# A change to a kernel

A Trainium2 kernel in Tile. Each change is traced through the code before it is run; then its result is given, and at the end why.

## The inputs

From the reference program:

~~~python
kernel_name = 'mk_adj_preln_d1_adj_768_a9e594'
def setup_inputs(seed: int = 0):
    np.random.seed(seed)
    _w = jnp.asarray
    def _rec_inputs():
        import jax
        import jax.numpy as jnp
        _gk = jax.random.key(seed)
        x = -0.0004039 + 1 * jax.random.normal(jax.random.fold_in(_gk, 1), (128, 64, 768), jnp.float32)
        _a = jax.random.bernoulli(jax.random.fold_in(_gk, 2), 0.0625, (128, 64, 64))
        _a = jnp.logical_or(_a, jnp.swapaxes(_a, -1, -2))
        _a = jnp.logical_or(_a, jnp.eye(64, dtype=bool))
        _af = _a.astype(jnp.float32)
        adj = _af
        return x, adj
    x, adj = _rec_inputs()
    def _L0_gnn_setup():
        import jax, jax.numpy as jnp
        import numpy as np
        B, S, H, L = (32, 512, 768, 2)
        def _layer_norm(z, a, b, eps=0.001):
            mu = jnp.mean(z, axis=-1, keepdims=True)
            sigma = jnp.std(z, axis=-1, keepdims=True, ddof=1)
            return (z - mu) / (sigma + eps) * a + b
        key = jax.random.key(seed)
        ks = jax.random.split(key, 6)
        hidden_state = jax.random.normal(ks[0], (B, S, H), dtype=jnp.float32)
        adjacency_matrix = (jax.random.uniform(ks[1], (B, S, S)) < 0.2).astype(jnp.float32)
        W_left = 0.05 * jax.random.normal(ks[2], (L, H, H), dtype=jnp.float32)
        W_right = 0.05 * jax.random.normal(ks[3], (L, H, H), dtype=jnp.float32)
        W_lin = 0.05 * jax.random.normal(ks[4], (L, H, H), dtype=jnp.float32)
        b_lin = jnp.zeros((L, H), dtype=jnp.float32)
        ln_a = jnp.ones((L, H), dtype=jnp.float32)
        ln_b = jnp.zeros((L, H), dtype=jnp.float32)
        return {'hidden_state': hidden_state, 'adjacency_matrix': adjacency_matrix, 'W_left': W_left, 'W_right': W_right, 'W_lin': W_lin, 'b_lin': b_lin, 'ln_a': ln_a, 'ln_b': ln_b}
    _L0_gnn_all = _L0_gnn_setup()
    _L0_gnn_in = {k: v for k, v in _L0_gnn_all.items() if k in ('W_left', 'W_right', 'W_lin', 'b_lin', 'ln_a', 'ln_b', )}
    del _L0_gnn_all
    return {
        "x": x,
        "adj": adj,
        "L0_gnn_W_left": _L0_gnn_in["W_left"],
        "L0_gnn_W_right": _L0_gnn_in["W_right"],
        "L0_gnn_W_lin": _L0_gnn_in["W_lin"],
        "L0_gnn_b_lin": _L0_gnn_in["b_lin"],
        "L0_gnn_ln_a": _L0_gnn_in["ln_a"],
        "L0_gnn_ln_b": _L0_gnn_in["ln_b"],
    }
~~~

## The kernel

This version passes the check below.

~~~python
import math
from collections import deque
from contextlib import ExitStack
import concourse.bass as bass
import concourse.tile as tile
from concourse import mybir
from concourse._compat import with_exitstack
from concourse.masks import make_identity
F32 = mybir.dt.float32
I32 = mybir.dt.int32
AF = mybir.ActivationFunctionType
ALU = mybir.AluOpType
@with_exitstack
def kernel_body(
    ctx: ExitStack,
    tc: tile.TileContext,
    x: bass.AP,
    adj2: bass.AP,
    w_left: bass.AP,
    w_right: bass.AP,
    w_lin: bass.AP,
    b_lin: bass.AP,
    ln_a: bass.AP,
    ln_b: bass.AP,
    out: bass.AP,
):
    nc = tc.nc
    B, S, H = x.shape
    L = w_lin.shape[0]
    P = 128
    C = H // P
    HH = H // 2
    K2 = 2
    D = K2 * P
    PAIR = P // S
    Q = 4
    T = Q * P
    TH = T // 2
    NB = B * S // T
    assert L == 2 and PAIR == 2 and C == 3 * K2 and TH == D
    EPS_IN, EPS_LN, EPS_ATT = 1e-5, 1e-3, 1e-10
    ISTEMPER = 1.0 / math.sqrt(H)
    const = ctx.enter_context(tc.tile_pool(name="const", bufs=1))
    wpool = ctx.enter_context(tc.tile_pool(name="weights", bufs=1))
    big = ctx.enter_context(tc.tile_pool(name="big", bufs=2))
    stat = ctx.enter_context(tc.tile_pool(name="stat", bufs=4))
    dram = ctx.enter_context(tc.tile_pool(name="dram", bufs=1, space=bass.MemoryType.DRAM))
    ps_st = ctx.enter_context(tc.tile_pool(name="ps_st", bufs=1, space=bass.MemoryType.PSUM))
    ps_aux = ctx.enter_context(tc.tile_pool(name="ps_aux", bufs=2, space=bass.MemoryType.PSUM))
    ctx.enter_context(tc.manual_schedule())
    NBB = T // S
    adj_t = adj2.rearrange("(n h s) j k i -> n h j s (k i)", h=PAIR, s=Q)
    plan = {}
    idle = deque()
    none = [None]
    def put(slot, *fs):
        plan.setdefault(slot, []).extend(fs)
    def put_all(slot, fs, step=1):
        for f in fs:
            if f is not None:
                put(slot, f)
            slot += step
        return slot
    def run(slot):
        if slot in plan:
            for f in plan.pop(slot):
                f()
        elif idle:
            f = idle.popleft()
            if f is not None:
                f()
    SRC = {"l": w_left, "r": w_right, "n": w_lin}
    RAW = {9: (2, 1), 8: (0, 1), 13: (2, 0), 12: (1, 1), 3: (0, 2), 10: (1, 2), 11: (0, 0), 6: (1, 0), 14: (2, 2)}
    W_SUMS = ((9, "+", 9, 8), (5, "+", 8, 13), (8, "+", 8, 12), (0, "+", 8, 13), (4, "+", 3, 10),
              (11, "+", 11, 13), (1, "+", 4, 11), (7, "+", 6, 10), (6, "-", 12, 6), (12, "-", 14, 12),
              (12, "-", 12, 9), (6, "+", 6, 5), (2, "-", 9, 14), (10, "-", 14, 10), (10, "-", 10, 9),
              (3, "+", 3, 11), (7, "+", 7, 3))
    T_SUMS = (("ta", "+", "B0", "B2"), ("u1", "-", "B3", "B2"), ("u2", "-", "u1", "B0"), ("u0", "-", "B5", "B4"),
              ("u3", "-", "B1", "u0"), ("td", "+", "B3", "B4"), ("tb", "-", "B5", "B1"), ("te", "-", "B0", "u3"),
              ("tc", "+", "B1", "u2"), ("tg", "+", "B2", "B4"), ("tf", "+", "B3", "B5"))
    ORDER = ((8, "X", "ta", "+2"), (5, "Z", "u1", "-0+2"), (0, "X", "u2", "+3"), (1, "Y", "u3", "-3"),
             (12, "X", "B3", "-5"), (6, "V", "B0", "-2"), (2, "X", "td", "-4"), (4, "Y", "tb", "+1"),
             (10, "X", "B4", "+0-2"), (7, "V", "B1", "+3"), (3, "X", "u0", "+1-3"), (11, "Y", "te", "+0"),
             (13, "V", "tc", "-1"), (9, "Z", "tg", "+4"), (14, "V", "tf", "+5"))
    FIRST = {0: ("X", 8), 1: ("Z", 5), 3: ("Y", 1), 5: ("V", 6), 9: ("V", 7), 12: ("V", 13)}
    W = {}
    def load_w(l, kind):
        v = SRC[kind][l].rearrange("(c p) o -> p c o", p=P)
        t = W[l, kind] = [wpool.tile([P, K2, D], F32, name=f"w_{kind}_{s}") for s in range(len(ORDER))]
        for s, (i, j) in RAW.items():
            nc.sync.dma_start(t[s], v[:, j * K2:(j + 1) * K2, i * D:(i + 1) * D])
    def centre(l):
        t = W[l, "n"]
        for j in range(3):
            blocks = [s for s, (_, jj) in RAW.items() if jj == j]
            m = stat.tile([P, 3, K2], F32, name="wm", bufs=2)
            def means(blocks=blocks, m=m):
                for n, s in enumerate(blocks):
                    nc.vector.reduce_sum(m[:, n], t[s], axis=mybir.AxisListType.X)
                nc.vector.tensor_add(m[:, 0], m[:, 0], m[:, 1])
                nc.vector.tensor_add(m[:, 0], m[:, 0], m[:, 2])
                nc.vector.tensor_scalar_mul(m[:, 0], m[:, 0], 1.0 / H)
            idle.extend(none * (12 if j == 0 else 2))
            idle.append(means)
            for s in blocks:
                idle.extend(none * 3)
                idle.append(lambda s=s, m=m: nc.gpsimd.tensor_sub(
                    t[s], t[s], m[:, 0].unsqueeze(2).to_broadcast([P, K2, D])))
    def added(eng, o, sign, a, b):
        (eng.tensor_add if sign == "+" else eng.tensor_sub)(o, a, b)
    def sums_w(l, kind, eng):
        t = W[l, kind]
        return [lambda o=o, s=s, a=a, b=b: added(eng, t[o], s, t[a], t[b]) for o, s, a, b in W_SUMS]
    def later(fs, apart):
        for f in fs:
            idle.extend(none * apart)
            idle.append(f)
    HT, TS = {}, {}
    cols = []
    def tokens_of(key):
        ht = HT[key]
        r = {f"B{2 * j + t}": ht[:, j * K2:(j + 1) * K2, t * TH:(t + 1) * TH] for j in range(3) for t in range(2)}
        r.update(TS.get(key, {}))
        return r
    def sums_t(key, eng=nc.gpsimd):
        ts = TS[key] = {}
        def one(o, s, m, n):
            t = big.tile([P, K2, TH], F32, name="ts", bufs=13)
            b = tokens_of(key)
            added(eng, t, s, b[m], b[n])
            ts[o] = t
        return [lambda x=x: one(*x) for x in T_SUMS]
    def put_sums_t(key, first, step, base):
        fs = sums_t(key)
        put_all(first, fs[:5], step)
        for f, s in zip(fs[5:], (21, 22, 23, 24, 25, 27)):
            put(max(base + s, first + 5 * step), f)
    def read(p, to, i, seen):
        what = ORDER[i][3]
        for n in range(0, len(what), 2):
            sign, o = what[n], int(what[n + 1])
            if o not in seen:
                seen.add(o)
                nc.scalar.activation(to(o), p, AF.Copy, scale=1.0 if sign == "+" else -1.0)
            else:
                added(nc.vector, to(o), sign, to(o), p)
    def column(name, src):
        t = const.tile([P, C], F32, name=name)
        nc.sync.dma_start(t, src.rearrange("(c p) -> p c", p=P))
        return t
    KEPT = [[dram.tile([P, C, T], F32, name=f"h{l}_{u}") for u in range(NB)] for l in range(L)]
    ROWS = [dram.tile([NBB, S, H], F32, name=f"z_{u}") for u in range(NB)]
    ATT = [[dram.tile([P, Q, S], F32, name=f"att{l}_{u}") for u in range(NB)] for l in range(L)]
    ident = const.tile([P, P], F32, name="ident")
    make_identity(nc, ident)
    eps_in = const.tile([P, 1], F32, name="eps_in")
    nc.gpsimd.memset(eps_in, EPS_IN)
    floor = const.tile([P, 1], F32, name="floor")
    nc.gpsimd.memset(floor, 1e-30)
    diff = const.tile([P, S], I32, name="diff")
    tri = const.tile([P, 2, S], F32, name="tri")
    for h in range(PAIR):
        r = slice(h * S, (h + 1) * S)
        nc.gpsimd.iota(diff[r], pattern=[[-1, S]], base=0, channel_multiplier=1)
    nc.vector.tensor_scalar(tri[:, 0, :], diff, 0.0, None, op0=ALU.is_le)
    nc.vector.tensor_scalar(tri[:, 1, :], diff, 0.0, None, op0=ALU.is_gt)
    def mean_var(mv, halves):
        st = stat.tile([P, 2, 6], F32, name="st")
        for n in range(2):
            nc.vector.bn_stats(st[:, n, :], halves[n])
        nc.vector.bn_aggr(mv, st)
    XR = {}
    def load_rows(l, u, pool, engines=(nc.sync, nc.sync)):
        XR[l, u] = []
        if (l, u) == (0, 0):
            rows = x.rearrange("(n k h) s f -> n k (h s) f", k=Q, h=PAIR)
            for g in range(2):
                t = pool.tile([P, 2, H], F32, name="x", bufs=2)
                for k in range(2):
                    engines[k].dma_start(t[:, k, :], rows[0, 2 * g + k])
                    XR[l, u].append(t[:, k, :])
            return
        for g in range(2):
            t = pool.tile([P, 2, H], F32, name="x", bufs=2)
            for a in range(4):
                i = 4 * g + a
                src = x[u * NBB + i] if l == 0 else ROWS[u][i]
                nc.sync.dma_start(t[a * 32:(a + 1) * 32], src.rearrange("(k j) h -> j k h", k=2))
            XR[l, u].extend([t[:, 0, :], t[:, 1, :]])
    def load_h(which, l, u):
        ht = HT[which, l, u] = big.tile([P, C, T], F32, name="ht")
        nc.sync.dma_start(ht, KEPT[l][u])
    def affine(which, l, u, step=1):
        def part(c0):
            for c in range(c0, c0 + step):
                ht = HT[which, l, u][:, c, :]
                nc.scalar.activation(ht, ht, AF.Relu, bias=cols[1][:, c:c + 1], scale=cols[0][:, c:c + 1])
        return [lambda c=c: part(c) for c in range(0, C if l else 0, step)]
    def transpose_rows(l, u, pool):
        key, xr, todo = (1, l, u), XR[l, u], []
        if l == 0:
            mv = stat.tile([P, Q, 2], F32, name="mv0", bufs=2)
            sd = stat.tile([P, Q], F32, name="sd0", bufs=2)
            rs = stat.tile([P, Q], F32, name="rs0", bufs=2)
            nb = stat.tile([P, Q], F32, name="nb0", bufs=2)
            def scale(q0, q1):
                nc.scalar.activation(sd[:, q0:q1], mv[:, q0:q1, 1], AF.Sqrt, bias=eps_in)
                nc.vector.reciprocal(rs[:, q0:q1], sd[:, q0:q1])
                nc.vector.scalar_tensor_tensor(nb[:, q0:q1], mv[:, q0:q1, 0], -1.0, rs[:, q0:q1],
                                               op0=ALU.mult, op1=ALU.mult)
            def norm(q):
                nc.scalar.activation(xr[q], xr[q], AF.Relu, bias=nb[:, q:q + 1], scale=rs[:, q:q + 1])
            stats = [lambda q=q: mean_var(mv[:, q, :], [xr[q][:, :HH], xr[q][:, HH:]]) for q in range(Q)]
            norms = [lambda q=q: norm(q) for q in range(Q)]
            if u:
                for f in stats + [lambda: scale(0, Q)] + norms:
                    todo.extend([f, None])
            else:
                scales = [lambda q=q: scale(q, q + 1) for q in range(Q)]
                todo.append(stats[0])
                for q in range(Q):
                    todo.extend(stats[q + 1:q + 2] + [scales[q], norms[q]])
        if (l, u) == (0, 0):
            ht = HT[key] = big.tile([P, C, T], F32, name="ht")
            def turn(c0):
                p = ps_aux.tile([P, 2, T], F32, name="aux")
                for c in range(2):
                    for q in range(Q):
                        nc.tensor.transpose(p[:, c, q * P:(q + 1) * P],
                                            xr[q][:, (c0 + c) * P:(c0 + c + 1) * P], ident)
                for c in range(2):
                    nc.scalar.copy(ht[:, c0 + c, :].rearrange("p (a g s) -> p g a s", a=4, g=2),
                                   p[:, c].rearrange("p (g a s) -> p g a s", a=4, g=2))
            for c in range(0, C, 2):
                todo.append(lambda c=c: turn(c))
            todo.append(lambda: nc.sync.dma_start(KEPT[l][u], ht))
            return todo
        xb = pool.tile([P, H // 32, Q, 32], F32, name="xb", bufs=1)
        def store():
            to = KEPT[l][u].rearrange("(b i) c t -> i c b t", b=4)
            for a in range(4):
                nc.sync.dma_start(to[:, :, :, a * P:(a + 1) * P],
                                  xb[a * 32:(a + 1) * 32].rearrange("i (c b) q j -> i c b (q j)", b=4))
        for q in range(Q):
            todo.append(lambda q=q: nc.vector.transpose(
                xb[:, :, q, :], xr[q].rearrange("p (b j) -> p b j", j=32)))
            todo.append(None)
        todo.append(store)
        return todo
    def pass_one(l, aside):
        with tc.tile_pool(name=f"one{l}", bufs=2, reuse_waits="tile") as sp:
            ADJ, CHAIN, M = {}, {}, {}
            def load_adj(u):
                ADJ[u] = sp.tile([P, Q, 2, S], F32, name="adj")
                for h in range(PAIR):
                    nc.sync.dma_start(ADJ[u][h * S:(h + 1) * S].rearrange("p s k i -> p s (k i)"), adj_t[u, h])
            def softmax(u):
                return [lambda: next(CHAIN[u], None)] * 7
            def prepare(u):
                todo = transpose_rows(l, u, sp)
                todo.append(lambda: load_h(1, l, u))
                if u + 1 < NB:
                    todo.append(lambda: load_rows(l, u + 1, sp))
                todo.extend(softmax(u - 2) if u > 1 else [])
                todo.append(lambda: load_adj(u))
                todo.extend(none * ((9 if u > 1 else 15) if l else 0))
                return todo + affine(1, l, u)
            def project(u, k, just):
                b, w = lambda: tokens_of((1, l, u)), W[l, "lr"[k]]
                bank, seen = {}, set()
                for i, (at, t, _) in ((i, (o[1], o[2], o[3])) for i, o in enumerate(ORDER)):
                    new = i in FIRST
                    if new:
                        bank[at] = ps_st.tile([P, 2 * TH], F32, name=at)
                    p = bank[at].rearrange("p (g t) -> p g t", g=2)
                    for g in range(2):
                        for c in range(K2):
                            nc.tensor.matmul(p[:, g], w[ORDER[i][0]][:, c, g * P:(g + 1) * P], b()[t][:, c, :],
                                             start=(new and g == c == 0), stop=(c == K2 - 1), skip_group_check=True)
                        if g == 0:
                            run(30 * k + 2 * i)
                    if i == 0 and k == 0:
                        if u:
                            scores(u - 1)
                        M[u] = sp.tile([P, C, NBB, 2, S], F32, name="m", bufs=1)
                    read(p.rearrange("p g (b s) -> p g b s", s=S),
                         lambda o: M[u][:, o // 2 * K2:(o // 2 + 1) * K2, o % 2 * 4:o % 2 * 4 + 4, k, :], i, seen)
                    for f in just.get(i, ()):
                        f()
                    run(30 * k + 2 * i + 1)
            def scores(u):
                ht, m, adj = HT[1, l, u], M[u], ADJ[u]
                p = ps_aux.tile([P, 2, T], F32, name="aux")[:, 0].rearrange("p (q m) -> p q m", q=Q)
                for q in range(Q):
                    for c in range(C):
                        for h in range(PAIR):
                            b = q * PAIR + h
                            nc.tensor.matmul(p[h * S:(h + 1) * S, q, :], ht[:, c, b * S:(b + 1) * S],
                                             m[:, c, b].rearrange("p k j -> p (k j)"),
                                             start=(c == 0), stop=(c == C - 1))
                def chain():
                    wm = sp.tile([P, Q, 2, S], F32, name="wm", bufs=1)
                    for k in range(2):
                        nc.gpsimd.tensor_tensor(wm[:, :, k], adj[:, :, 1 - k],
                                                tri[:, k].unsqueeze(1).to_broadcast([P, Q, S]), op=ALU.mult)
                    yield
                    flat = wm.rearrange("p q k j -> p (q k j)")
                    nc.vector.tensor_tensor(flat, p.rearrange("p q m -> p (q m)"), flat, op=ALU.mult)
                    yield
                    v = adj[:, :, 0, :]
                    nc.vector.tensor_add(v, wm[:, :, 0], wm[:, :, 1])
                    yield
                    nc.scalar.activation(v, v, AF.Exp, scale=ISTEMPER)
                    yield
                    nc.vector.tensor_mul(v, v, adj[:, :, 1, :])
                    s = stat.tile([P, Q], F32, name="s", bufs=2)
                    nc.vector.reduce_sum(s, v, axis=mybir.AxisListType.X)
                    yield
                    nc.vector.tensor_scalar_add(s, s, EPS_ATT)
                    nc.vector.reciprocal(s, s)
                    nc.vector.tensor_tensor(v, v, s.unsqueeze(2).to_broadcast([P, Q, S]), op=ALU.mult)
                    yield
                    at = flat[:, :Q * S].rearrange("p (g q i) -> p g q i", g=2, q=Q)
                    nc.vector.transpose(at.rearrange("p g q i -> p q g i"),
                                        v.rearrange("p q (g j) -> p q g j", g=2))
                    to = ATT[l][u].rearrange("(b g j) q (h i) -> b h g j q i", b=2, g=2, h=2)
                    for a in range(4):
                        for g in range(2):
                            nc.sync.dma_start(to[a // 2, a % 2, g], at[a * 32:(a + 1) * 32, g])
                CHAIN[u] = chain()
            just = {}
            if l == 0:
                load_rows(0, 0, sp, (nc.sync, nc.scalar))
                warm = stat.tile([P, 1], F32, name="warm", bufs=1)
                nc.scalar.activation(warm, eps_in, AF.Sqrt)
                load_w(0, "l")
                load_w(0, "r")
                for f in transpose_rows(0, 0, sp):
                    if f:
                        f()
                t, w = deque(sums_t((1, 0, 0), nc.vector)), deque(sums_w(0, "l", nc.vector))
                needs = ("twww", "t", "wt", "ttwww", "wwww", "w", "tw", "t", "ww", "ww", "", "t", "t", "t", "t")
                for i, what in enumerate(needs):
                    for f in [(t if c == "t" else w).popleft() for c in what]:
                        if i < 3:
                            f()
                        else:
                            just.setdefault(i - 3, []).append(f)
                assert not t and not w
            load_adj(0)
            load_rows(l, 1, sp)
            if l == 0:
                cols.extend([column("a_col", ln_a[0]), column("b_col", ln_b[0])])
            for u in range(NB):
                slot = 0
                if u == 0:
                    if l == 0:
                        rs = sums_w(0, "r", nc.gpsimd)
                        def hold():
                            t = stat.tile([P, 1], F32, name="hold", bufs=1)
                            nc.gpsimd.tensor_copy(t, M[0][:, 0, 4, 0, :1])
                        put(16, hold)
                        for n in range(0, len(rs), 3):
                            put(17 + n // 3, *rs[n:n + 3])
                    slot = 14
                if u + 1 < NB:
                    slot = put_all(slot, prepare(u + 1))
                    nxt = (1, l, u + 1)
                else:
                    put(8, lambda: load_h(2, l, 0))
                    slot = put_all(9, softmax(u - 1) + none * 4 + affine(2, l, 0))
                    nxt = (2, l, 0)
                assert slot <= 47
                put_sums_t(nxt, max(slot, 40), 2 if slot <= 40 else 1, 30)
                if u in aside:
                    aside[u]()
                for k in range(2):
                    project(u, k, just if k == 0 and u == 0 else {})
                assert not plan
            for f in list(idle):
                if f:
                    f()
            idle.clear()
            AHEAD.append(fresh(l, 0, (0, 1)))
            scores(NB - 1)
            for f in softmax(NB - 1):
                f()
    rows = {}
    def row(name, src, n0, n1, to):
        rows[name] = to
        nc.sync.dma_start(to, bass.AP(tensor=src.tensor, offset=src.offset + n0, ap=[[0, P], [1, n1 - n0]]))
    def bias(l):
        t = big.tile([P, 4, D], F32, name="bias", bufs=1)
        for i, to in enumerate((1, 2, 0)):
            row(f"b{i}", b_lin[l], i * D, (i + 1) * D, t[:, to])
        bm = stat.tile([P, 3], F32, name="bm", bufs=1)
        def centred():
            nc.vector.reduce_sum(bm, t[:, :3], axis=mybir.AxisListType.X)
            nc.vector.tensor_add(bm[:, 0:1], bm[:, 0:1], bm[:, 1:2])
            nc.vector.tensor_add(bm[:, 0:1], bm[:, 0:1], bm[:, 2:3])
            nc.vector.tensor_scalar_mul(bm[:, 0:1], bm[:, 0:1], -1.0 / H)
            nc.vector.tensor_scalar_add(t[:, :3], t[:, :3], bm[:, 0:1])
        def combined():
            nc.vector.tensor_add(t[:, 1], t[:, 1], t[:, 0])
            nc.vector.tensor_add(t[:, 3], t[:, 1], t[:, 2])
            for n in (0, 2):
                nc.vector.tensor_scalar_mul(t[:, n], t[:, n], -1.0)
        later([centred, combined], 6)
        return t
    AHEAD = []
    PRELOAD = {0: 0, 3: 1, 5: 2, 9: 3}
    def fresh(l, i, rs):
        bank = ps_st.tile([P, 2 * TH], F32, name=FIRST[i][0])
        b = bank.rearrange("p (r d) -> p r d", r=2)[:, :len(rs)]
        if i in PRELOAD:
            nc.scalar.copy(b, rows["bias", l][:, PRELOAD[i]].unsqueeze(1).to_broadcast([P, len(rs), D]))
        return b
    def pass_two(l, aside):
        last = l == L - 1
        with tc.tile_pool(name=f"two{l}", bufs=2, reuse_waits="tile") as sp:
            if last:
                for name, src in (("a", ln_a), ("b", ln_b)):
                    row(name, src[l], 0, H, sp.tile([P, H], F32, name=name, bufs=1))
            AT, HL = {}, {}
            def load(u):
                if (2, l, u) not in HT:
                    load_h(2, l, u)
                AT[u] = sp.tile([P, Q, S], F32, name="at", bufs=3)
                nc.sync.dma_start(AT[u], ATT[l][u])
            def context(u, r):
                hl, at = HL[u], AT[u]
                lo, hi = slice(0, S), slice(S, P)
                cx = [ps_aux.tile([P, 2, T], F32, name="aux") for _ in range(2)]
                for n in range(2):
                    for (j, k, i) in ((lo, 0, lo), (hi, 0, hi), (lo, 1, hi), (hi, 1, lo)):
                        q = r + 2 * k
                        m = n if j == lo else 1 - n
                        nc.tensor.matmul(cx[k][i, m, :HH], at[j, q, :], hl[j, q, m * HH:(m + 1) * HH],
                                         start=True, stop=True)
                return [c[:, :, :HH] for c in cx]
            def batch(r, k, h):
                return 4 * (h if k == 0 else 1 - h) + r + 2 * k
            XS = {}
            def residual(u, r):
                XS[u, r] = [sp.tile([P, H], F32, name="xr", bufs=4) for _ in range(2)]
                for k in range(2):
                    for h in range(PAIR):
                        nc.sync.dma_start(XS[u, r][k][h * S:(h + 1) * S], x[u * NBB + batch(r, k, h)])
            def finish(u, r):
                cx = context(u, r)
                zs = [sp.tile([P, H], F32, name="z", bufs=4 if last else 3) for _ in range(2)]
                if last and not u and not r:
                    residual(u, r)
                two = "p (n d) -> p n d"
                ss = stat.tile([P, 2], F32, name="ss")
                sd = stat.tile([P, 2], F32, name="sd1")
                rs = stat.tile([P, 2], F32, name="rs1")
                for k in range(2):
                    nc.scalar.activation(zs[k].rearrange(two, n=2), cx[k], AF.Square, accum_out=ss[:, k:k + 1])
                nc.scalar.activation(sd, ss, AF.Sqrt, bias=floor, scale=1.0 / (H - 1.0))
                def inverse():
                    nc.vector.tensor_scalar_add(rs, sd, EPS_LN)
                    nc.vector.reciprocal(rs, rs)
                def scaled(k):
                    if last:
                        nc.vector.scalar_tensor_tensor(
                            zs[k].rearrange(two, n=2), cx[k], rs[:, k:k + 1],
                            rows["a"].rearrange(two, n=2), op0=ALU.mult, op1=ALU.mult)
                        nc.gpsimd.tensor_add(zs[k], zs[k], rows["b"])
                        return
                    nc.scalar.activation(zs[k].rearrange(two, n=2), cx[k], AF.Copy, scale=rs[:, k:k + 1])
                    for h in range(PAIR):
                        nc.sync.dma_start(ROWS[u][batch(r, k, h)], zs[k][h * S:(h + 1) * S])
                def done(k):
                    if last:
                        xs = XS[u, r]
                        nc.vector.scalar_tensor_tensor(xs[k], zs[k], 0.0, xs[k], op0=ALU.max, op1=ALU.add)
                        for h in range(PAIR):
                            nc.sync.dma_start(out[u * NBB + batch(r, k, h)], xs[k][h * S:(h + 1) * S])
                        if k and (u < NB - 1 or r == 0):
                            residual(u + r, 1 - r)
                return [inverse] + [lambda k=k: scaled(k) for k in range(2)] + [lambda k=k: done(k) for k in range(2)]
            def linear(u, rs, base, ends, more):
                b, w = tokens_of((2, l, u)), W[l, "n"]
                if rs[0] == 0:
                    HL[u] = sp.tile([P, Q, H], F32, name="hl", bufs=2)
                hl, seen = HL[u], set()
                bank = {"X": AHEAD.pop()}
                early = {0: 3, 2: 5, 6: 9}
                for i, (s, at, t, _) in enumerate(ORDER):
                    if i in FIRST and i not in PRELOAD:
                        bank[at] = fresh(l, i, rs)
                    p = bank[at]
                    for n, r in enumerate(rs):
                        for c in range(K2):
                            nc.tensor.matmul(p[:, n], b[t][:, c, r * P:(r + 1) * P], w[s][:, c, :],
                                             start=(i in FIRST and i not in PRELOAD and n == c == 0),
                                             stop=(c == K2 - 1), skip_group_check=True)
                        if n == 0:
                            run(base + 2 * i)
                    read(p, lambda o: hl[:, o % 2 * 2 + rs[0]:o % 2 * 2 + rs[0] + len(rs), o // 2 * D:(o // 2 + 1) * D],
                         i, seen)
                    if i in early:
                        bank[FIRST[early[i]][0]] = fresh(l, early[i], rs)
                    if i == 11 and more:
                        AHEAD.append(fresh(l, 0, more))
                    if i in ends:
                        what, slots = ends[i]
                        for f, n in zip(finish(*what), slots):
                            put(n, f)
                    run(base + 2 * i + 1)
            load(0)
            for u in range(NB):
                turn = not last and u >= NB - 2
                if u + 1 < NB:
                    load(u + 1)
                    put_all(9 if u else 15, affine(2, l, u + 1))
                    put_sums_t((2, l, u + 1), 15 if u else 21, 1, 0)
                    if turn:
                        load_rows(1, 0, sp)
                        put_all(10, transpose_rows(1, 0, sp), 2)
                    if u in aside:
                        aside[u]()
                    ends = {}
                    if u:
                        ends = {0: ((u - 1, 0), (6, 7, 8, 11, 12)), 7: ((u - 1, 1), (20, 21, 22, 30, 30))}
                    linear(u, (0, 1), 0, ends, (0, 1) if u + 2 < NB else (0,))
                    for n in sorted(plan):
                        plan[n - 30] = plan.pop(n)
                else:
                    if turn:
                        load_h(1, 1, 0)
                        put_all(22, affine(1, 1, 0))
                        put_sums_t((1, 1, 0), 30, 2, 30)
                    linear(u, (0,), 0, {0: ((u - 1, 0), (12, 13, 15, 19, 21)),
                                        11: ((u - 1, 1), (34, 35, 36, 42, 44))}, (1,))
                    linear(u, (1,), 30, {4: ((u, 0), (50, 51, 52, 56, 58))}, ())
                    for n in sorted(plan):
                        run(n)
                    for f in finish(u, 1):
                        f()
    def one_aside(l):
        def begin():
            load_w(l, "n")
            centre(l)
            later(sums_w(l, "n", nc.gpsimd), 3)
            rows["bias", l] = bias(l)
        return begin
    def two_aside(kind):
        def begin():
            load_w(1, kind)
            later(sums_w(1, kind, nc.gpsimd), 4)
        return begin
    pass_one(0, {1: one_aside(0)})
    pass_two(0, {1: two_aside("l"), 2: two_aside("r")})
    pass_one(1, {1: one_aside(1)})
    pass_two(1, {})
def kernel(x, adj, L0_gnn_W_left, L0_gnn_W_right, L0_gnn_W_lin, L0_gnn_b_lin, L0_gnn_ln_a, L0_gnn_ln_b):
    import numpy as np
    import concourse.bacc as bacc
    from concourse.bass_utils import run_bass_kernel_spmd
    x, adj = np.asarray(x), np.asarray(adj)
    given = {
        "x": x,
        "adj2": np.stack([adj.transpose(0, 2, 1), adj], axis=2),
        "w_left": np.asarray(L0_gnn_W_left).transpose(0, 2, 1),
        "w_right": np.asarray(L0_gnn_W_right).transpose(0, 2, 1),
        "w_lin": np.asarray(L0_gnn_W_lin).transpose(0, 2, 1),
        "b_lin": np.asarray(L0_gnn_b_lin),
        "ln_a": np.asarray(L0_gnn_ln_a),
        "ln_b": np.asarray(L0_gnn_ln_b),
    }
    nc = bacc.Bacc("TRN2", target_bir_lowering=False, num_devices=1)
    arrays, args = {}, []
    for name, a in given.items():
        arrays[f"in_{name}_dram"] = a = np.ascontiguousarray(a)
        args.append(nc.dram_tensor(f"in_{name}_dram", a.shape, mybir.dt.from_np(a.dtype), kind="ExternalInput").ap())
    args.append(nc.dram_tensor("out_0_dram", x.shape, F32, kind="ExternalOutput").ap())
    with tile.TileContext(nc) as tc:
        kernel_body(tc, *args)
    r = run_bass_kernel_spmd(nc, [arrays], core_ids=[0])
    return r.results[0]["out_0_dram"]
~~~

## The check

Each version is built for the chip and then run in the instruction-level simulator with its race detector on. The run must end, and the outputs must be finite and agree with the reference within bounds. A version can fail by a data race, a semaphore race, a deadlock, NaN or inf, wrong values, a read of memory that it has not written, or a refusal by the build. The simulator fills memory that was never written with NaN and refuses most reads of bytes that still belong to an earlier tile. Tile gives a tile its slot at its first write; tiles of one tag take their slots in the order in which the code first writes them, while other ready work may be reordered; a deadlock over slots is found when the kernel is built.

## Change 1, to the kernel above

~~~diff
--- before.py
+++ after.py
@@ -255,7 +255,7 @@
                 for h in range(PAIR):
                     nc.sync.dma_start(ADJ[u][h * S:(h + 1) * S].rearrange("p s k i -> p s (k i)"), adj_t[u, h])
             def softmax(u):
-                return [lambda: next(CHAIN[u], None)] * 7
+                return [lambda: next(CHAIN[u], None)] * 8
             def prepare(u):
                 todo = transpose_rows(l, u, sp)
                 todo.append(lambda: load_h(1, l, u))
@@ -295,9 +295,11 @@
                     for c in range(C):
                         for h in range(PAIR):
                             b = q * PAIR + h
-                            nc.tensor.matmul(p[h * S:(h + 1) * S, q, :], ht[:, c, b * S:(b + 1) * S],
-                                             m[:, c, b].rearrange("p k j -> p (k j)"),
-                                             start=(c == 0), stop=(c == C - 1))
+                            mb = m[:, c, b].rearrange("p k j -> p (k j)")
+                            for e in (0, 32):
+                                nc.tensor.matmul(p[h * S + e:h * S + e + 32, q, e:e + 96],
+                                                 ht[:, c, b * S + e:b * S + e + 32], mb[:, e:e + 96],
+                                                 start=(c == 0), stop=(c == C - 1))
                 def chain():
                     wm = sp.tile([P, Q, 2, S], F32, name="wm", bufs=1)
                     for k in range(2):
@@ -305,8 +307,11 @@
                                                 tri[:, k].unsqueeze(1).to_broadcast([P, Q, S]), op=ALU.mult)
                     yield
                     flat = wm.rearrange("p q k j -> p (q k j)")
-                    nc.vector.tensor_tensor(flat, p.rearrange("p q m -> p (q m)"), flat, op=ALU.mult)
-                    yield
+                    for i in range(0, P, 32):
+                        r = wm.rearrange("p q k j -> p q (k j)")[i:i + 32, :, i % S:i % S + 96]
+                        nc.vector.tensor_tensor(r, p[i:i + 32, :, i % S:i % S + 96], r, op=ALU.mult)
+                        if i % S:
+                            yield
                     v = adj[:, :, 0, :]
                     nc.vector.tensor_add(v, wm[:, :, 0], wm[:, :, 1])
                     yield
~~~

### Trace

1. The hunks.
- Hunk 1: `softmax` returns 8 calls of `next(CHAIN[u], None)` instead of 7. It touches the slot counts in `prepare`, in the last-block branch and `assert slot <= 47`.
- Hunk 2: each score matmul becomes two, with 32 output partitions and 96 columns each, into bank 0 of the `aux` PSUM tile. It changes the slices of `ht`, `m` and `p`.
- Hunk 3: the one mask multiply becomes four VectorE `tensor_tensor` ops on 32 partitions each, on `wm` and `p`, with two yields in place of one.

2. Generator segments. The yields are now: after the mask, after i=32, after i=96 (`i % S` is 32 for those and 0 for i=0 and 64), after the add, after Exp, after the sum, after the normalise. That is 7 yields and 8 segments. The eighth `next` runs the transpose and the `ATT` stores, so 8 calls finish the chain.

3. Slot counts, against `assert slot <= 47`.
- Layer 0, `transpose_rows` with u>0: 9 functions with a `None` each make 18, four transposes with `None` make 8, `store` makes 1, total 27.
- `prepare(u)` adds `load_h` 1, `load_rows` 1, softmax 8 when u>1, `load_adj` 1: 38 from slot 0.
- First trip: `slot = 14`, `prepare(1)` has no softmax, 14+30 = 44.
- Layer 1: 9+1+1+8+1+9+6 = 35. First trip: 14+9+1+1+1+15+6 = 47, as before the change.
- Last trip u=15: 9+8+4+6 = 27 in layer 1, 21 in layer 0.
All are within 47. `max(slot, 40)` stays 40 for the changed trips, so `put_sums_t` puts its sums at the same slots.

4. Does the chain exist when called, and does the longer chain collide with a slot reuse? In trip u, `prepare(u+1)` steps `CHAIN[u-1]`, which `scores(u - 1)` builds after slot 0 of `project(u, 0)`. The chain runs at slots 29 to 36 in layer 0, 11 to 18 in layer 1, and 9 to 16 on the last trip.
- `load_adj(u+1)` follows in the list, at slot 37 or 19. It reuses the slot of `ADJ[u-1]` (bufs=2), whose last reader is the transpose in segment 8, traced one slot earlier.
- `affine(1, l, u+1)` in layer 1 moves to slots 29 to 34, ahead of the sums at 40.
- `wm` (bufs=1) is released by the stores in segment 8, before the next chain begins a trip later.
- The `aux` tile's last read is segment 3, also a trip before the next `scores`.
No wait points forward in the trace.

5. Which columns matter? With `iota(diff[r], pattern=[[-1, S]], base=0, channel_multiplier=1)` issued per half, `diff` is i−j for i counted from the slice start. So `tri[:, 0]` is j ≥ i and `tri[:, 1]` is j < i. The flat column is k·64+j.
- Rows i in 0..31 (e=0) get columns 0..95: all of k=0, and k=1 for j in 0..31. The skipped k=1, j ≥ 32 needs j < i, impossible for i ≤ 31.
- Rows i in 32..63 (e=32) get columns 32..127. The skipped k=0, j ≤ 31 needs j ≥ i, impossible for i ≥ 32.
The skipped entries have mask 0.

6. Does step 5 depend on how iota counts the channel in the upper half? The Trainium skill does not say. If it counted absolute partitions, rows 64..127 would have i−j > 0 for every j, so k=0 would be fully masked there and the two batches of a pair would be treated differently. The loop over `h` with the same `base=0` writes both halves alike, and the passing values rest on that. With the opposite sign the triangles would swap, but the pattern step −1 on j and multiplier +1 on i fix i−j. The mask stands as in step 5.

7. Are unwritten PSUM bytes read? The multiply reads `p[i:i + 32, :, i % S:i % S + 96]`: partitions 0..31 columns 0..95, 32..63 columns 32..127, 64..95 columns 0..95, 96..127 columns 32..127. The matmuls write `p[h * S + e:h * S + e + 32, q, e:e + 96]`, the same four rectangles for q = 0..3. Reads and writes coincide.

8. The skipped part of `wm`. The GpSimd `tensor_tensor(wm[:, :, k], adj[:, :, 1 - k], tri...)` writes all of `wm` for both k. The skipped entries hold adj·0 = 0, which is what the full multiply gave for finite scores. `tensor_add(v, wm[:, :, 0], wm[:, :, 1])` therefore sees the same values, all written.

9. Accumulation bits. The Trainium skill page "PSUM — Partial Sum Buffer" states that a first matmul with `start` clears the written-bits of the whole bank on the quadrants it writes, so two open groups in one bank and quadrant that both begin with `start` would clash. Here (h, e) = (0,0), (0,32), (1,0), (1,32) land in quadrants 0, 1, 2, 3, each its own.
- q=0, c=0: four starts, each clearing only its quadrant. c=1..5 add on the same columns.
- q=1, c=0: the start clears the bits of q=0's finished group and leaves its data; it writes fp32 columns 128+e to 223+e.
- q=3 ends at column 384+32+95 = 511, the last of the bank.
`q` is the outer loop and matmuls complete in program order, so no group is interrupted.

10. Matmul operands. `ht[:, c, b * S + e:b * S + e + 32]` is [128, 32]; for b=7, e=32 it ends at 512 = T. `mb[:, e:e + 96]` is [128, 96] within a contiguous 128. The outputs start at partitions 0, 32, 64, 96. The Trainium skill page "TensorE: Matmul & The Clock Gate" allows these starts for column tiles, with outputs on `32j:32j+32`, and reports a 4×4 packing measured. The same page quotes a hardware bug for quadrant 3 in a bus table. Whether the builder refuses an fp32 32-column tile at partition 96 is not visible in the printed lines. All four are column tiles over full rows, so the row-tile bank rule does not apply.

11. The new VectorE ops. Each has one PSUM input, one SBUF input and an SBUF output, all starting at the same partition i and spanning one quadrant, shape [32, 4, 96]. With a single SBUF input the two-quadrant hang cannot start. Tile orders them after the GpSimd mask, after the matmuls on that bank, and before the add. The `read` ops traced between segments 2 and 3 touch `ps_st` banks and `M`, not `aux` or `wm`. No tile changes size.

12. Weighing. No step led to a fault that the printed lines make certain. The riskiest new access is the PSUM read of a partly written bank, closed by the matching slices in step 7 and by the full write of `wm` in step 8. The remaining doubt is a build refusal of the column tile at partition 96, possible but unsupported by the code. The version is expected to pass.

Verdict before the run: it passes the check (chance of passing: 82 in 100).

### Result

The version passed the check. It also gave the right result on a Trainium2 chip.

## Why change 1 passed

A near version read memory that it had not written, or went out of bounds:

~~~text
RuntimeError: Attempt to read data for psum tensor aux_669 (id: 19) accessed memory that's potentially conflicting with
  - aux_283 (line 228, id: 4)
~~~

From that version to this one:

~~~diff
--- before.py
+++ after.py
@@ -158,6 +158,4 @@
     floor = const.tile([P, 1], F32, name="floor")
     nc.gpsimd.memset(floor, 1e-30)
-    for _ in range(2):
-        nc.vector.memset(ps_aux.tile([P, 2, T], F32, name="aux"), 0.0)
     diff = const.tile([P, S], I32, name="diff")
     tri = const.tile([P, 2, S], F32, name="tri")
@@ -258,5 +256,5 @@
                     nc.sync.dma_start(ADJ[u][h * S:(h + 1) * S].rearrange("p s k i -> p s (k i)"), adj_t[u, h])
             def softmax(u):
-                return [lambda: next(CHAIN[u], None)] * 7
+                return [lambda: next(CHAIN[u], None)] * 8
             def prepare(u):
                 todo = transpose_rows(l, u, sp)
@@ -310,6 +308,9 @@
                     yield
                     flat = wm.rearrange("p q k j -> p (q k j)")
-                    nc.vector.tensor_tensor(flat, p.rearrange("p q m -> p (q m)"), flat, op=ALU.mult)
-                    yield
+                    for i in range(0, P, 32):
+                        r = wm.rearrange("p q k j -> p q (k j)")[i:i + 32, :, i % S:i % S + 96]
+                        nc.vector.tensor_tensor(r, p[i:i + 32, :, i % S:i % S + 96], r, op=ALU.mult)
+                        if i % S:
+                            yield
                     v = adj[:, :, 0, :]
                     nc.vector.tensor_add(v, wm[:, :, 0], wm[:, :, 1])
~~~

The narrowed matmuls write only `p[h * S + e:h * S + e + 32, q, e:e + 96]`, leaving 32 of 128 columns per `q` unwritten in each quadrant of the `aux` tile. The multiply keeps this safe: it reads `p[i:i + 32, :, i % S:i % S + 96]`, the same four rectangles.

The near version kept these matmuls with the full read `p.rearrange("p q m -> p (q m)")` and zeroed two `aux` tiles at the start. The message is the check's rule at work: most reads of bytes that still belong to an earlier tile are refused, this one included. The two memsets wrote earlier tiles of the tag, and `turn` then rewrote both slots, so the gaps of `aux_669`, likely the first `scores` tile, still belonged to `aux_283`, a `turn` tile: line 228 of the near version is the `ps_aux.tile` line of `turn`. In the original kernel the full read was protected by matmuls that wrote all 128 columns.

On a chip the leftover bytes would be multiplied by mask 0, which gives 0 only for finite data (not run).

The skipped `wm` entries hold 0 from the GpSimd product with `tri`. The Trainium skill page "PSUM — Partial Sum Buffer" states that a start clears bits per bank and quadrant, so the four groups are independent. The eighth `next` reaches the `ATT` stores.

The trace in hindsight. Step 7 decided it by matching read slices to written slices, with steps 5 and 8 closing the skipped entries.

Step 6 had no page on how iota counts the channel in the upper half and inferred it from the passing kernel; the correct values now agree with the mask it assumed. Step 10 left open whether an fp32 32-column tile at partition 96 is accepted, given the quadrant 3 remark in the bus table. The build accepted it and the chip run gave the right result, so that remark does not forbid this output placement.

To carry over. When matmuls are narrowed to write part of a PSUM tile, check that every reader of that tile is cut to the same partitions and columns. A memset on an earlier tile of the same tag does not count as a write of the later tile.
